# A change to a kernel

A Trainium2 kernel in raw Bass. Each change is traced through the code before it is run; then its result is given, and at the end why.

## The inputs

From the reference program:

~~~python
kernel_name = 'mk_gnn_resnorm_d2_gnn_r32_3bb84b'
~~~

The reference program's inputs, by name, type and shape:

~~~text
x: float32 [256, 768]
src: int32 [4096]
dst: int32 [4096]
L0_gnn_W1: float32 [768, 6144]
L0_gnn_a_src1: float32 [8, 768]
L0_gnn_a_dst1: float32 [8, 768]
L0_gnn_b1: float32 [6144]
L0_gnn_W2: float32 [6144, 768]
L0_gnn_a_src2: float32 [1, 768]
L0_gnn_a_dst2: float32 [1, 768]
L0_gnn_b2: float32 [768]
L1_gnn_W1: float32 [768, 1024]
L1_gnn_a_src1: float32 [4, 256]
L1_gnn_a_dst1: float32 [4, 256]
L1_gnn_b1: float32 [1024]
L1_gnn_g1: float32 [1024]
L1_gnn_be1: float32 [1024]
L1_gnn_Wr1: float32 [768, 1024]
L1_gnn_br1: float32 [1024]
L1_gnn_W2: float32 [1024, 768]
L1_gnn_a_src2: float32 [1, 768]
L1_gnn_a_dst2: float32 [1, 768]
L1_gnn_b2: float32 [768]
L1_gnn_g2: float32 [768]
L1_gnn_be2: float32 [768]
L1_gnn_Wr2: float32 [1024, 768]
L1_gnn_br2: float32 [768]
~~~

## The kernel

This version passes the check below. Parts that the changes do not touch are left out, as marked.

~~~python
from contextlib import ExitStack
import concourse.bass as bass
from concourse import mybir
ALU = mybir.AluOpType
ACT = mybir.ActivationFunctionType
F32 = mybir.dt.float32
F32R = mybir.dt.float32r
BF16 = mybir.dt.bfloat16
I32 = mybir.dt.int32
P = 128
N = 256
NT = N // P
D = 768
KD = D // P
H0 = 8
H1, C1 = 4, 256
HC = H1 * C1
KH = HC // P
E = 4096
ET = E // P
BANK = 512
SLOPE = 0.2
EPS = 1e-5
FAR = -1.0e30
CH = KD
# ... lines 26 to 29 left out
A_CONV2, A_GAT1A, A_GAT1B, A_GAT2 = H0, H0 + 1, H0 + 2, H0 + 3
HH = H1 // 2
HW = HH * C1
def block1_plan():
    plan = []
# ... lines 35 to 38 left out
    def group(what, part, k, width, who, slots, used):
        nonlocal pool, dve
        g = group.n % RG
        group.n += 1
        loads[g] += 1
        free = free_at[g]
        for m, (slot, need) in enumerate(zip(slots, used)):
            if who == "dve":
                dve += 1
            else:
                pool += 1
            plan.append(dict(what=what, part=part, k=k + m, width=width, raw_group=g, raw_at=m * width,
                             first=m == 0, chunks=len(slots), free=free, full=16 * loads[g],
                             ring_at=slot * width, used=need, who=who,
                             lo=dve if who == "dve" else pool, n=used0 + len(plan)))
        free_at[g] = (who, dve if who == "dve" else pool)
    group.n = 0
    slots_w = CH * D // HW
    wide = 4 * KD
    for i in range(0, wide, 3):
        slots, needs = [], []
        for j in range(i, i + 3):
            slots.append(j % slots_w)
            if j < slots_w:
                needs.append(used0 - CH + (HW * (j + 1) - 1) // D + 1)
# ... lines 64 to 81 stand in the diff
              b1_W2, b1_as2, b1_ad2, b1_b2, b1_g2, b1_be2, b1_Wr2, b1_br2, out):
    plan = block1_plan()
    wide_chunks = 2 * KD
    ctx = ExitStack()
    with ctx:
        def sb(name, shape, dt=F32):
            return ctx.enter_context(nc.sbuf_tensor(name, shape, dt))
        def sem(name):
            return ctx.enter_context(nc.semaphore(name))
        x_sb = sb("x_sb", [P, NT, D])
        xT_hi = sb("xT_hi", [P, KD, N], F32R)
        xT_lo = sb("xT_lo", [P, KD, N], F32R)
        counts = sb("counts", [P, NT, N])
        far = sb("far", [P, NT, N])
        ident = sb("ident", [P, P])
# ... lines 97 to 104 left out
        hs = sb("hs", [P, NT * HC])
# ... lines 106 to 109 left out
        zT_hi = sb("zT_hi", [P, KH, N], F32R)
        zT_lo = sb("zT_lo", [P, KH, N], F32R)
        z = sb("z", [P, KH * N])
        am = sb("am", [P, H1, NT, N])
        e1 = sb("e1", [P, H1, NT, N])
        e2 = sb("e2", [P, H1, NT, N])
        b1_cols = sb("b1_cols", [P, H0 * KD])
        b1_rows = sb("b1_rows", [H0 * KD, P])
        rows_hc = sb("rows_hc", [P, 4, HC])
        rows_d = sb("rows_d", [P, 4, D])
        S = 2 * H1
# ... lines 121 to 128 left out
        zsum = sb("zsum", [P, S])
        rz = sb("rz", [P, S])
        stats = sb("stats", [P, NT, 2, 6])
        mv = sb("mv", [P, NT, 2])
        ve = sb("ve", [P, NT])
        rstd = sb("rstd", [P, NT])
        half = sb("half", [P, 1])
# ... lines 136 to 138 left out
        per_home = ET // len(hot_homes)
        def hot(t, which):
            at = ((t % per_home) * 2 + which) * N
            return hot_homes[t // per_home][:, at:at + N]
        iota_i = hs[:, 0:N].bitcast(I32)
        ps = ctx.enter_context(nc.psum_tensor("ps", [P, 8 * BANK], F32))
# ... lines 145 to 150 stand in the diff
        lo_by = {"pool": sem("lo_pool"), "dve": sem("lo_dve")}
        chunk_used = sem("chunk_used")
        x_loaded = sem("x_loaded")
        b2_loaded = sem("b2_loaded")
        edges_loaded = sem("edges_loaded")
        b1_loaded = sem("b1_loaded")
        rows_loaded = sem("rows_loaded")
# ... lines 158 to 175 left out
        h_lo_done = sem("h_lo_done")
# ... lines 177 to 184 left out
        exps_done = sem("exps_done")
        emax_done = sem("emax_done")
        p_done = sem("p_done")
        rz_done = sem("rz_done")
        norm_done = sem("norm_done")
# ... lines 190 to 198 left out
        nat_done = sem("nat_done")
        biased = sem("biased")
        stats_done = sem("stats_done")
        aggr_done = sem("aggr_done")
        ve_done = sem("ve_done")
        rstd_done = sem("rstd_done")
        norm1 = sem("norm1")
        norm2 = sem("norm2")
        x1_done = sem("x1_done")
        x1T_ps = sem("x1T_ps")
        x1T_hi_done = sem("x1T_hi_done")
        x1T_lo_done = sem("x1T_lo_done")
        r_added = sem("r_added")
        h1_done = sem("h1_done")
        h1T_ps = sem("h1T_ps")
        h1T_hi_done = sem("h1T_hi_done")
# ... lines 215 to 220 stand in the diff
        def slot_hi(c):
            return ring_hi[:, c * D:(c + 1) * D]
        def slot_lo(c):
            return ring_lo[:, c * D:(c + 1) * D]
        def raw_chunk(c):
            return raw[:, c // 2, (c % 2) * D:(c % 2 + 1) * D]
        def split_hi(eng, p, c, reused=True):
            if c % 2 == 0:
                eng.wait_ge(raw_full[c // 2], 16 * p + 16)
            if reused:
                eng.wait_ge(chunk_used, CH * p + c - CH + 1)
            eng.activation(slot_hi(c), raw_chunk(c), ACT.Copy).then_inc(hi_done, 1)
        def split_lo(eng, p, c):
            eng.wait_ge(hi_done, CH * p + c + 1)
            eng.tensor_tensor(slot_lo(c), raw_chunk(c), slot_hi(c).bitcast(F32), ALU.subtract)\
               .then_inc(lo_by["pool" if c < POOL_CH else "dve"], 1)
        def split_hi1(eng, q):
            if q["first"]:
                eng.wait_ge(raw_full[q["raw_group"]], q["full"])
            eng.wait_ge(chunk_used, q["used"])
            w = q["width"]
            eng.activation(ring_hi[:, q["ring_at"]:q["ring_at"] + w],
                           raw[:, q["raw_group"], q["raw_at"]:q["raw_at"] + w], ACT.Copy)\
               .then_inc(hi_done, 1)
        def split_lo1(eng, q):
            eng.wait_ge(hi_done, q["n"] + 1)
            w = q["width"]
            eng.tensor_tensor(ring_lo[:, q["ring_at"]:q["ring_at"] + w],
                              raw[:, q["raw_group"], q["raw_at"]:q["raw_at"] + w],
                              ring_hi[:, q["ring_at"]:q["ring_at"] + w].bitcast(F32), ALU.subtract)\
               .then_inc(lo_by[q["who"]], 1)
        def is_gat1(a):
            return isinstance(a, int) and a in (A_GAT1A, A_GAT1B)
        def heads_of(a):
            return HH if is_gat1(a) else 1
        def first_head(a):
            return HH * (a - A_GAT1A) if is_gat1(a) else 0
        def feat(t, a, i):
            if is_gat1(a):
                at = i * HC + (a - A_GAT1A) * HW
                return t[:, at:at + HW]
            return t[:, i * D:(i + 1) * D]
# ... lines 263 to 270 left out
        def s_at(a, k):
            return (a - A_GAT1A) * BANK + k * N if is_gat1(a) else S_AT
        def elu_at(h, q):
            if isinstance(h, int) and h == 0:
                return ELU_AT[(q + 1) % 3]
            return ELU_AT[q]
        def heads_before(a):
# ... lines 278 to 283 stand in the diff
        @block.sync
        def _(sp):
            w1 = b0_W1.rearrange("(k p) (h c) -> p k h c", p=P, c=D)
            w2 = b0_W2.rearrange("(h k p) c -> p h k c", p=P, k=KD)
            def load(p, g, view):
# ... lines 289 to 302 left out
            sp.dma_start(x_sb[:, :, :], x.rearrange("(t p) c -> p t c", p=P)).then_inc(x_loaded, 16)
# ... lines 304 to 327 left out
        def _(pool):
# ... lines 329 to 334 left out
            pool.memset(half[:, :], -0.5).then_inc(consts, 1)
            for c in range(POOL_CH):
                split_lo(pool, 0, c)
            def features_lo(a):
                for i in range(NT):
                    pool.wait_ge(h_hi_done, 2 * a + i + 1)
                    pool.tensor_tensor(feat(h_lo, a, i), feat(hs, a, i), feat(h_hi, a, i).bitcast(F32),
                                       ALU.subtract).then_inc(h_lo_done, 1)
# ... lines 343 to 353 left out
            for i in range(NT):
                pool.tensor_tensor(x_sb[:, i, :], x_sb[:, i, :], rows_d[:, 3, :], ALU.add).then_inc(xb_done, 1)
            with pool.Fori(1, H0) as h:
                head(h)
            def inverse_root(n, i):
                pool.wait_ge(ve_done, NT * n + i + 1)
                pool.tensor_tensor(rstd[:, i:i + 1], ve[:, i:i + 1], half[:, :], ALU.pow).then_inc(rstd_done, 1)
# ... lines 361 to 387 stand in the diff
                    inverse_root(n, i)
        @block.scalar
        def _(act):
            def load_att(n, a_src, a_dst, width, reused=True):
                if reused:
# ... lines 393 to 403 left out
            act.activation(rstd[:, 0:1], half[:, :], ACT.Exp).then_inc(table_loaded, 1)
            for b in range(3):
                act.wait_ge(xT_ps, b + 1)
                act.activation(xT_hi[:, 2 * b:2 * b + 2, :].rearrange("p k n -> p (k n)"),
                               ps[:, (5 + b) * BANK:(6 + b) * BANK], ACT.Copy).then_inc(xT_hi_done, 1)
            for c in range(CH):
                split_hi(act, 0, c, reused=False)
            act.dma_start(rows_d[:, 3, :], b0_b2.partition_broadcast(P)).then_inc(b2_loaded, 16)
            def features_copy(a, chunks):
                act.wait_ge(chunk_used, chunks)
# ... lines 414 to 419 left out
            def exps(a):
                act.wait_ge(bias_done, 2 * a + 2)
                for k in range(first_head(a), first_head(a) + heads_of(a)):
                    for i in range(NT):
                        c = 2 * k + i
                        act.activation(e1[:, k, i, :], am[:, k, i, :], ACT.Exp, bias=bias1[:, c:c + 1])\
                           .then_inc(exps_done, 1)
                        act.activation(e2[:, k, i, :], am[:, k, i, :], ACT.Exp, bias=bias2[:, c:c + 1],
                                       scale=SLOPE).then_inc(exps_done, 1)
            def weights_hi(a):
                for k in range(heads_of(a)):
                    act.wait_ge(pT_ps, heads_before(a) + k + 1)
                    at = pT_at(a, k)
                    act.activation(pT_hi[:, first_head(a) + k, :, :].rearrange("p j n -> p (j n)"),
                                   ps[:, at:at + 2 * N], ACT.Copy).then_inc(pT_hi_done, 1)
# ... lines 435 to 483 left out
            for n, v in enumerate((b1_b1, b1_g1, b1_be1, b1_br1)):
                act.dma_start(rows_hc[:, n, :], v.partition_broadcast(P)).then_inc(rows_loaded, 16)
            for n, v in enumerate((b1_b2, b1_g2, b1_be2)):
                act.dma_start(rows_d[:, n, :], v.partition_broadcast(P)).then_inc(rows_loaded, 16)
# ... lines 488 to 492 left out
            act.wait_ge(h_lo_done, 2)
            features_copy(1, 2 * CH)
            act.wait_ge(b1_ready, 1)
            elu(0, first=True)
            features_hi(1)
            softmax_and_elu(1)
            with act.Fori(2, H0 - 1) as h:
                head(h)
# ... lines 501 to 563 stand in the diff
                return ((0, BANK, 0), (BANK, D, BANK)) if i == 0 else ((0, N, D), (N, D, 2 * BANK))
            def product(at, i, lhs_hi, lhs_lo, w_hi, w_lo, start, stop, bank2_wait=None):
                last = None
                for n, (a, b) in enumerate(three(lhs_hi, lhs_lo, w_hi, w_lo)):
                    for lo, hi, to in pieces(i):
                        if to == 2 * BANK and n == 0 and bank2_wait is not None:
                            pe.wait_ge(*bank2_wait)
                        last = pe.matmul(ps[:, at + to:at + to + hi - lo], a, b[:, lo:hi],
# ... lines 572 to 581 left out
            def project_chunk(p, h, c, loop=False):
                chunk(p, c)
                for i in range(NT):
                    wait = (z_done, 6 * h - 4) if c == 0 and i == 1 and loop else None
                    last = product(PROJ, i, node_tile(xT_hi, c, i), node_tile(xT_lo, c, i),
                                   slot_hi(c), slot_lo(c), c == 0, c == CH - 1, wait)
                last.then_inc(chunk_used, 1)
            def accumulate(p, h, c, last_head=False):
# ... lines 590 to 592 left out
                for i in range(NT):
                    last = product(ACC, i, node_tile(zT_hi, c, i), node_tile(zT_lo, c, i),
                                   slot_hi(c), slot_lo(c), False, last_head and c == CH - 1)
                last.then_inc(chunk_used, 1)
            def scores(a):
                pe.wait_ge(a_src_done, before(a) + 2 * heads_of(a))
                for k in range(heads_of(a)):
                    for j in range(NT):
                        c, at = 2 * (first_head(a) + k) + j, s_at(a, k) + j * P
                        last = pe.transpose(ps[:, at:at + P], a_s[:, c:c + 1].to_broadcast([P, P]), ident[:, :])
# ... lines 603 to 613 stand in the diff
                pe.wait_ge(h_lo_done, 2 * h + 2)
                pe.wait_ge(pT_lo_done, h + 1)
                for q in range(3):
                    if elu_at(h, q) == ELU_AT[0] and isinstance(h, int) and h == 0:
                        pe.wait_ge(hs_done, 4)
                    for c in range(2):
                        ch = (2 * q + c) * P
                        at = elu_at(h, q) + c * N
                        for j in range(NT):
                            f = [feat(t, 0, j)[:, ch:ch + P] for t in (h_hi, h_lo)]
                            for n, (a, b) in enumerate(three(*f, pT_hi[:, 0, j, :], pT_lo[:, 0, j, :])):
                                last = pe.matmul(ps[:, at:at + N], a, b,
                                                 start=c == 0 and j == 0 and n == 0,
                                                 stop=j == NT - 1 and n == PASSES - 1, skip_group_check=True)
                    last.then_inc(agg_done, 1)
            def aggregate(a):
                pe.wait_ge(h_lo_done, 2 * a + 2)
                pe.wait_ge(pT_lo_done, heads_before(a) + 1)
                for i in range(NT):
                    for j in range(NT):
                        w = [t[:, 0, j, i * P:(i + 1) * P] for t in (pT_hi, pT_lo)]
                        for n, (l, r) in enumerate(three(*w, feat(h_hi, a, j), feat(h_lo, a, j))):
                            for lo, hi in ((0, BANK), (BANK, D)):
                                last = pe.matmul(ps[:, NAT_AT[i] + lo:NAT_AT[i] + hi], l, r[:, lo:hi],
                                                 start=j == 0 and n == 0, stop=j == NT - 1 and n == PASSES - 1)
                    last.then_inc(nat_done, 1)
# ... lines 640 to 693 left out
                accumulate(PHASES - 1, H0 - 1, c, last_head=True)
            pe.wait_ge(z_done, 6 * H0)
            scores(A_CONV2)
            weights(A_CONV2)
            aggregate(A_CONV2)
# ... lines 699 to 707 stand in the diff
                for i in range(NT):
                    to = at + i * HC + q["part"] * HW
                    for n, (a, b) in enumerate(three(node_tile(xT_hi, k, i), node_tile(xT_lo, k, i),
                                                     ring_hi[:, w:w + HW], ring_lo[:, w:w + HW])):
                        last = pe.matmul(ps[:, to:to + HW], a, b, start=k == 0 and n == 0,
                                         stop=k == KD - 1 and n == PASSES - 1)
                last.then_inc(chunk_used, 1)
            def narrow_product(q, at):
                pe.wait_ge(lo_by[q["who"]], q["lo"])
                k, w = q["k"], q["ring_at"]
# ... lines 718 to 740 stand in the diff
                for i in range(NT):
                    for k in range(HH):
                        for j in range(NT):
                            f = [feat(t, a, j)[:, k * C1:(k + 1) * C1] for t in (h_hi, h_lo)]
                            w = [t[:, first_head(a) + k, j, i * P:(i + 1) * P] for t in (pT_hi, pT_lo)]
                            for n, (l, r) in enumerate(three(*w, *f)):
                                to = i * HC + (a - A_GAT1A) * HW + k * C1
# ... lines 748 to 772 stand in the diff
                dve.wait_ge(xT_hi_done, b + 1)
                dve.tensor_tensor(xT_lo[:, 2 * b:2 * b + 2, :].rearrange("p k n -> p (k n)"),
                                  ps[:, (5 + b) * BANK:(6 + b) * BANK],
                                  xT_hi[:, 2 * b:2 * b + 2, :].rearrange("p k n -> p (k n)").bitcast(F32),
                                  ALU.subtract).then_inc(xT_lo_done, 1)
# ... lines 778 to 784 left out
            dve.tensor_copy(b1_cols[:, :], ps[:, 3 * BANK:3 * BANK + H0 * KD]).then_inc(b1_ready, 1)
# ... lines 786 to 811 left out
            def maxima(a):
                upto = before(a) + 2 * heads_of(a)
                first = first_head(a)
                small = slice(2 * first, 2 * (first + heads_of(a)))
                dve.wait_ge(a_dst_done, upto)
                dve.wait_ge(scores_bc, a + 1)
                dve.tensor_scalar(a_d2[:, small], a_d[:, small], SLOPE, None, ALU.mult).then_inc(slope_done, 1)
                for k in range(heads_of(a)):
                    for i in range(NT):
                        c = 2 * (first + k) + i
                        dve.tensor_tensor_reduce(am[:, first + k, i, :], ps[:, s_at(a, k):s_at(a, k) + N],
                                                 far[:, i, :], 1.0, -3.0e38, ALU.add, ALU.max, mx[:, c:c + 1])\
                           .then_inc(masked, 1)
                dve.wait_ge(masked, upto)
                dve.tensor_tensor(zc[:, small], mx[:, small], a_d[:, small], ALU.add).then_inc(top_done, 1)
                dve.wait_ge(top_done, a + 1)
                dve.scalar_tensor_tensor(mm[:, small], zc[:, small], SLOPE, zc[:, small], ALU.mult, ALU.max)\
                   .then_inc(m_done, 1)
                dve.wait_ge(m_done, a + 1)
                dve.tensor_tensor(bias1[:, small], a_d[:, small], mm[:, small], ALU.subtract).then_inc(bias_done, 1)
                dve.tensor_tensor(bias2[:, small], a_d2[:, small], mm[:, small], ALU.subtract).then_inc(bias_done, 1)
# ... lines 833 to 853 stand in the diff
                    at = pT_at(a, k)
                    g = first_head(a) + k
                    dve.tensor_tensor(pT_lo[:, g, :, :].rearrange("p j n -> p (j n)"), ps[:, at:at + 2 * N],
                                      pT_hi[:, g, :, :].rearrange("p j n -> p (j n)").bitcast(F32),
                                      ALU.subtract).then_inc(pT_lo_done, 1)
            def elu(h):
                for q in range(3):
                    pair = z[:, 2 * q * N:(2 * q + 2) * N]
                    dve.wait_ge(elu_exp, 6 * h + 2 * q + 2)
                    dve.tensor_scalar(pair, pair, 1.0, -1.0, ALU.min, ALU.add).then_inc(elu_neg, 1)
                    dve.wait_ge(elu_neg, 3 * h + q + 1)
                    for c in range(2):
                        t = 2 * q + c
                        dve.scalar_tensor_tensor(z[:, t * N:(t + 1) * N],
                                                 ps[:, elu_at(h, q) + c * N:elu_at(h, q) + (c + 1) * N],
                                                 b1_cols[:, bass.ds(KD * h + t, 1)], z[:, t * N:(t + 1) * N],
                                                 ALU.add, ALU.max).then_inc(z_done, 1)
# ... lines 871 to 873 left out
            def elu_lo(h, q):
                dve.wait_ge(z_hi_done, 3 * h + q + 1)
                hi = zT_hi[:, 2 * q:2 * q + 2, :].rearrange("p k n -> p (k n)")
# ... lines 877 to 882 left out
            for i in range(NT):
                dve.wait_ge(counted, i + 1)
                dve.tensor_copy(counts[:, i, :], ps[:, (6 + i) * BANK:(6 + i) * BANK + N]).then_inc(counts_copied, 1)
            dve.wait_ge(counts_copied, NT)
            for i in range(NT):
                loops = counts[:, i, i * P:(i + 1) * P]
                dve.tensor_tensor(loops, loops, ident[:, :], ALU.add).then_inc(counts_done, 1)
            dve.wait_ge(counts_done, NT)
            dve.tensor_scalar(far[:, :, :], counts[:, :, :], 0.0, FAR, ALU.is_equal, ALU.mult).then_inc(far_done, 1)
# ... lines 892 to 904 left out
            weights_lo(0)
            for c in range(POOL_CH, CH):
                split_lo(dve, 2, c)
            elu(0)
            softmax_and_elu(1)
# ... lines 910 to 1016 stand in the diff
                dve.tensor_scalar(x_sb[:, i, :], y[i], mv[:, i, 0:1], rstd[:, i:i + 1], ALU.subtract, ALU.mult)\
                   .then_inc(out_ready, 1)
INPUTS = ["x", "src", "dst"] \
    + ["L0_gnn_" + n for n in ("W1", "a_src1", "a_dst1", "b1", "W2", "a_src2", "a_dst2", "b2")] \
    + ["L1_gnn_" + n for n in ("W1", "a_src1", "a_dst1", "b1", "g1", "be1", "Wr1", "br1",
                               "W2", "a_src2", "a_dst2", "b2", "g2", "be2", "Wr2", "br2")]
def kernel(**inputs):
# ... lines 1024 to 1028 left out
    for name in INPUTS:
        a = np.ascontiguousarray(inputs[name])
        arrays[f"in_{name}"] = a
        args.append(nc.dram_tensor(f"in_{name}", a.shape, mybir.dt.from_np(a.dtype), kind="ExternalInput").ap())
# ... lines 1033 to 1036 left out
~~~

## The check

Each version is built for the chip and then run in the instruction-level simulator with its race detector on. The run must end, and the outputs must be finite and agree with the reference within bounds. A version can fail by a data race, a semaphore race, a deadlock, NaN or inf, wrong values, a read of memory that it has not written, or a refusal by the build. The simulator fills memory that was never written with NaN and refuses most reads of bytes that still belong to an earlier tile.

## Change 1, to the kernel above

~~~diff
--- before.py
+++ after.py
@@ -64,18 +64,19 @@
             else:
                 needs.append(used0 + j - slots_w + 1)
         half, k = divmod(i, KD)
-        group("W1" if half < 2 else "Wr1", half % 2, k, HW, "dve" if i == 2 * 3 else "pool", slots, needs)
+        group("W1" if half < 2 else "Wr1", half % 2, k, HW, "dve" if i in (6, 9) else "pool", slots, needs)
     for i in range(0, 2 * KH, 2):
         slots, needs = [], []
         for j in (i, i + 1):
-            slots.append(j % CH)
+            slot = (j + 4) % CH
+            slots.append(slot)
             if j < CH:
-                lo, hi = D * j // HW, (D * (j + 1) - 1) // HW
+                lo, hi = D * slot // HW, (D * (slot + 1) - 1) // HW
                 needs.append(used0 + max(max(m for m in range(wide) if m % slots_w == v)
                                          for v in range(lo, hi + 1)) + 1)
             else:
                 needs.append(used0 + wide + j - CH + 1)
-        group("W2" if i < KH else "Wr2", 0, i % KH, D, "dve" if i in (2, 6) else "pool", slots, needs)
+        group("W2" if i < KH else "Wr2", 0, i % KH, D, "dve" if i in (6, 10) else "pool", slots, needs)
     return plan
 def build_gnn(nc, x, src, dst, b0_W1, b0_as1, b0_ad1, b0_b1, b0_W2, b0_as2, b0_ad2, b0_b2,
               b1_W1, b1_as1, b1_ad1, b1_b1, b1_g1, b1_be1, b1_Wr1, b1_br1,
@@ -145,6 +146,8 @@
         PROJ, ACC = 0, 3 * BANK
         S_AT, T_AT = 6 * BANK, 7 * BANK
         NAT_AT = [0, 6 * BANK]
+        X1T_AT = [3 * BANK, 4 * BANK, 5 * BANK]
+        H1T_AT = [4 * BANK, 6 * BANK, 5 * BANK, 7 * BANK]
         ELU_AT = [2 * BANK, 6 * BANK, 7 * BANK]
         raw_full = [sem(f"raw_full{g}") for g in range(RG)]
         hi_done = sem("hi_done")
@@ -215,6 +218,7 @@
         h1T_lo_done = sem("h1T_lo_done")
         r2_added = sem("r2_added")
         shifted = sem("shifted")
+        wr2_tile = sem("wr2_tile")
         out_ready = sem("out_ready")
         stored = sem("stored")
         block = ctx.enter_context(nc.Block())
@@ -278,6 +282,8 @@
             return a if not isinstance(a, int) or a <= A_GAT1A else a + min(a - A_GAT1A, 2) * (HH - 1)
         def before(a):
             return 2 * heads_before(a)
+        def scaled_late(a):
+            return isinstance(a, int) and a >= A_CONV2
         PASSES = 3
         def three(hi_a, lo_a, hi_b, lo_b):
             return ((hi_a, hi_b), (hi_a, lo_b), (lo_a, hi_b))
@@ -361,27 +367,27 @@
             mine = [q for q in plan if q["who"] == "pool"]
             wide = [q for q in mine if q["width"] == HW]
             narrow = [q for q in mine if q["width"] == D]
-            for q in wide[:3]:
+            for q in wide[:6]:
                 split_lo1(pool, q)
             features_lo(A_CONV2)
-            for q in wide[3:6]:
+            for i in range(NT):
+                inverse_root(0, i)
+            for q in wide[6:9]:
                 split_lo1(pool, q)
-            for i in range(NT):
-                inverse_root(0, i)
             features_lo(A_GAT1A)
-            for q in wide[6:12]:
+            for q in wide[9:12]:
                 split_lo1(pool, q)
             features_lo(A_GAT1B)
             for q in wide[12:]:
                 split_lo1(pool, q)
-            for q in narrow[:4]:
+            for q in narrow[:3]:
                 split_lo1(pool, q)
             for i in range(NT):
                 inverse_root(1, i)
-            for q in narrow[4:6]:
+            for q in narrow[3:10]:
                 split_lo1(pool, q)
             features_lo(A_GAT2)
-            for q in narrow[6:]:
+            for q in narrow[10:]:
                 split_lo1(pool, q)
             for n in (2, 3):
                 for i in range(NT):
@@ -501,63 +507,56 @@
             head(H0 - 1, last=True)
             act.wait_ge(xb_done, NT)
             act.dma_start(rows_d[:, 3, :], b1_br2.partition_broadcast(P)).then_inc(rows_loaded, 16)
-            for q in plan[:3]:
-                split_hi1(act, q)
+            def chunks_hi(first, end):
+                for q in plan[first:end]:
+                    split_hi1(act, q)
+            chunks_hi(0, 6)
             features_copy(A_CONV2, CH * PHASES)
             features_hi(A_CONV2)
             load_att(A_GAT1A, b1_as1.rearrange("h c -> (h c)"), b1_ad1.rearrange("h c -> (h c)"), HC)
             exps(A_CONV2)
-            for q in plan[3:5]:
-                split_hi1(act, q)
             weights_hi(A_CONV2)
-            for q in plan[5:9]:
-                split_hi1(act, q)
-            for i in range(NT):
-                act.wait_ge(x1T_ps, i + 1)
-                at = ACC + 2 * i * BANK
-                act.activation(xT_hi[:, :, i * P:(i + 1) * P],
-                               ps[:, at:at + D].rearrange("p (k n) -> p k n", n=P), ACT.Copy)\
-                   .then_inc(x1T_hi_done, 1)
-            for q in plan[9:13]:
-                split_hi1(act, q)
+            chunks_hi(6, 9)
+            for b in range(KD // 2):
+                act.wait_ge(x1T_ps, b + 1)
+                act.activation(xT_hi[:, 2 * b:2 * b + 2, :].rearrange("p k n -> p (k n)"),
+                               ps[:, X1T_AT[b]:X1T_AT[b] + 2 * N], ACT.Copy).then_inc(x1T_hi_done, 1)
+            chunks_hi(9, 14)
             features_copy(A_GAT1A, plan[KD - 1]["n"] + 1)
+            chunks_hi(14, 15)
             features_hi(A_GAT1A)
-            for q in plan[13:16]:
-                split_hi1(act, q)
+            chunks_hi(15, 19)
             exps(A_GAT1A)
             features_copy(A_GAT1B, plan[2 * KD - 1]["n"] + 1)
+            chunks_hi(19, 21)
+            weights_hi(A_GAT1A)
+            chunks_hi(21, 22)
             features_hi(A_GAT1B)
-            for q in plan[16:20]:
-                split_hi1(act, q)
-            weights_hi(A_GAT1A)
-            exps(A_GAT1B)
+            chunks_hi(22, 25)
             act.wait_ge(a_dst_done, before(A_GAT2))
             for half_at, v in ((0, b1_as2), (1, b1_ad2)):
                 act.dma_start(att[:, half_at * D:(half_at + 1) * D], v[0:1, :].partition_broadcast(P))\
                    .then_inc(att_loaded, 16)
-            for q in plan[20:24]:
-                split_hi1(act, q)
+            exps(A_GAT1B)
+            chunks_hi(25, 26)
             weights_hi(A_GAT1B)
-            for q in plan[24:30]:
-                split_hi1(act, q)
-            for i in range(NT):
-                act.wait_ge(h1T_ps, i + 1)
-                at = 4 * BANK + i * HC
-                act.activation(zT_hi[:, :, i * P:(i + 1) * P],
-                               ps[:, at:at + HC].rearrange("p (k n) -> p k n", n=P), ACT.Copy)\
-                   .then_inc(h1T_hi_done, 1)
-            for q in plan[30:34]:
-                split_hi1(act, q)
+            chunks_hi(26, 30)
+            def h1_hi(b):
+                act.wait_ge(h1T_ps, b + 1)
+                act.activation(zT_hi[:, 2 * b:2 * b + 2, :].rearrange("p k n -> p (k n)"),
+                               ps[:, H1T_AT[b]:H1T_AT[b] + 2 * N], ACT.Copy).then_inc(h1T_hi_done, 1)
+            h1_hi(0)
+            h1_hi(1)
+            chunks_hi(30, 31)
+            h1_hi(2)
+            h1_hi(3)
+            chunks_hi(31, 37)
             features_copy(A_GAT2, plan[4 * KD + KH - 1]["n"] + 1)
+            chunks_hi(37, 38)
             features_hi(A_GAT2)
-            for q in plan[34:36]:
-                split_hi1(act, q)
+            chunks_hi(38, 40)
             exps(A_GAT2)
-            for q in plan[36:38]:
-                split_hi1(act, q)
             weights_hi(A_GAT2)
-            for q in plan[38:]:
-                split_hi1(act, q)
         @block.tensor
         def _(pe):
             def pieces(i):
@@ -603,11 +602,15 @@
                 last.then_inc(scores_bc, 1)
             def weights(a):
                 for k in range(heads_of(a)):
-                    pe.wait_ge(norm_done, before(a) + 2 * (k + 1))
+                    if scaled_late(a):
+                        pe.wait_ge(p_done, before(a) + 2 * (k + 1))
+                    else:
+                        pe.wait_ge(norm_done, before(a) + 2 * (k + 1))
+                    t = e2 if scaled_late(a) else am
                     for j in range(NT):
                         for i in range(NT):
                             at = pT_at(a, k) + j * N + i * P
-                            last = pe.transpose(ps[:, at:at + P], am[:, first_head(a) + k, i, j * P:(j + 1) * P],
+                            last = pe.transpose(ps[:, at:at + P], t[:, first_head(a) + k, i, j * P:(j + 1) * P],
                                                 ident[:, :])
                     last.then_inc(pT_ps, 1)
             def aggregate_T(h):
@@ -699,9 +702,10 @@
             for i in range(NT):
                 pe.wait_ge(x1_done, i + 1)
                 for k in range(KD):
-                    at = ACC + 2 * i * BANK + k * P
+                    at = X1T_AT[k // 2] + k % 2 * N + i * P
                     last = pe.transpose(ps[:, at:at + P], x_sb[:, i, k * P:(k + 1) * P], ident[:, :])
-                last.then_inc(x1T_ps, 1)
+                    if i == NT - 1 and k % 2 == 1:
+                        last.then_inc(x1T_ps, 1)
             def wide_product(q, at):
                 pe.wait_ge(lo_by[q["who"]], q["lo"])
                 k, w = q["k"], q["ring_at"]
@@ -718,23 +722,19 @@
                 for i in range(NT):
                     last = product(at, i, node_tile(zT_hi, k, i), node_tile(zT_lo, k, i),
                                    ring_hi[:, w:w + D], ring_lo[:, w:w + D], k == 0, k == KH - 1)
-                last.then_inc(chunk_used, 1)
-            pe.wait_ge(x1T_lo_done, NT)
+                    if q is plan[-1]:
+                        last.then_inc(wr2_tile, 1)
+                if q is not plan[-1]:
+                    last.then_inc(chunk_used, 1)
             w1a, w1b, wr1a, wr1b = (plan[n * KD:(n + 1) * KD] for n in range(4))
             for q in w1a:
+                if q["k"] % 2 == 0:
+                    pe.wait_ge(x1T_lo_done, q["k"] // 2 + 1)
                 wide_product(q, 0)
             for q in w1b:
-                if q["k"] == 4:
+                if q["k"] == 2:
                     scores(A_GAT1A)
                 wide_product(q, 0)
-            for q in wr1a:
-                wide_product(q, 4 * BANK)
-            for q in wr1b:
-                if q["k"] == 0:
-                    weights(A_GAT1A)
-                if q["k"] == 1:
-                    scores(A_GAT1B)
-                wide_product(q, 4 * BANK)
             def aggregate_half(a):
                 pe.wait_ge(h_lo_done, 2 * a + 2)
                 pe.wait_ge(pT_lo_done, heads_before(a) + HH)
@@ -748,25 +748,39 @@
                                 last = pe.matmul(ps[:, to:to + C1], l, r, start=k == 0 and j == 0 and n == 0,
                                                  stop=j == NT - 1 and n == PASSES - 1, skip_group_check=True)
                     last.then_inc(nat_done, 1)
-            aggregate_half(A_GAT1A)
-            weights(A_GAT1B)
-            aggregate_half(A_GAT1B)
-            for i in range(NT):
-                pe.wait_ge(h1_done, i + 1)
-                for k in range(KH):
-                    at = 4 * BANK + i * HC + k * P
-                    last = pe.transpose(ps[:, at:at + P], z[:, i * HC + k * P:i * HC + (k + 1) * P], ident[:, :])
-                last.then_inc(h1T_ps, 1)
-            pe.wait_ge(h1T_lo_done, NT)
-            for q in plan[4 * KD:4 * KD + KH]:
-                narrow_product(q, 0)
+            for q in wr1a:
+                if q["k"] == 2:
+                    weights(A_GAT1A)
+                if q["k"] == 4:
+                    scores(A_GAT1B)
+                wide_product(q, 4 * BANK)
+            for q in wr1b:
+                if q["k"] == 1:
+                    aggregate_half(A_GAT1A)
+                    weights(A_GAT1B)
+                if q["k"] == 2:
+                    aggregate_half(A_GAT1B)
+                wide_product(q, 4 * BANK)
+            for half_at in range(2):
+                for i in range(NT):
+                    pe.wait_ge(h1_done, NT * half_at + i + 1)
+                    for k in range(half_at * KH // 2, (half_at + 1) * KH // 2):
+                        at = H1T_AT[k // 2] + k % 2 * N + i * P
+                        last = pe.transpose(ps[:, at:at + P], z[:, i * HC + k * P:i * HC + (k + 1) * P], ident[:, :])
+                        if i == NT - 1 and k % 2 == 1:
+                            last.then_inc(h1T_ps, 1)
+                for q in plan[4 * KD + half_at * KH // 2:4 * KD + (half_at + 1) * KH // 2]:
+                    if q["k"] % 2 == 0:
+                        pe.wait_ge(h1T_lo_done, q["k"] // 2 + 1)
+                    narrow_product(q, 0)
             for q in plan[4 * KD + KH:]:
                 if q["k"] == 2:
                     scores(A_GAT2)
-                if q["k"] == 6:
+                if q["k"] == 4:
                     weights(A_GAT2)
+                if q["k"] == 5:
+                    aggregate(A_GAT2)
                 narrow_product(q, 3 * BANK)
-            aggregate(A_GAT2)
         @block.vector
         def _(dve):
             def input_lo(b):
@@ -833,21 +847,26 @@
             def normalise(a):
                 for k in range(heads_of(a)):
                     g = first_head(a) + k
-                    dve.wait_ge(exps_done, 2 * before(a) + 4 * (k + 1))
-                    dve.tensor_tensor(e1[:, g, :, :], e1[:, g, :, :], e2[:, g, :, :], ALU.max)\
-                       .then_inc(emax_done, 1)
-                    dve.wait_ge(emax_done, heads_before(a) + k + 1)
+                    for i in range(NT):
+                        dve.wait_ge(exps_done, 2 * before(a) + 4 * k + 2 * (i + 1))
+                        dve.tensor_tensor(e1[:, g, i, :], e1[:, g, i, :], e2[:, g, i, :], ALU.max)\
+                           .then_inc(emax_done, 1)
                     for i in range(NT):
                         c = 2 * g + i
+                        dve.wait_ge(emax_done, before(a) + 2 * k + i + 1)
                         dve.scalar_tensor_tensor(e2[:, g, i, :], e1[:, g, i, :], 1.0, counts[:, i, :], ALU.mult,
                                                  ALU.mult, accum_out=zsum[:, c:c + 1]).then_inc(p_done, 1)
-                    dve.wait_ge(p_done, before(a) + 2 * (k + 1))
-                    dve.reciprocal(rz[:, 2 * g:2 * g + 2], zsum[:, 2 * g:2 * g + 2]).then_inc(rz_done, 1)
-                    dve.wait_ge(rz_done, heads_before(a) + k + 1)
-                    for i in range(NT):
-                        c = 2 * g + i
-                        dve.tensor_scalar(am[:, g, i, :], e2[:, g, i, :], rz[:, c:c + 1], None,
-                                          ALU.mult).then_inc(norm_done, 1)
+                if scaled_late(a):
+                    return
+                inverse_sums(a)
+                dve.wait_ge(rz_done, a + 1)
+                for i in range(NT):
+                    dve.tensor_scalar(am[:, 0, i, :], e2[:, 0, i, :], rz[:, i:i + 1], None,
+                                      ALU.mult).then_inc(norm_done, 1)
+            def inverse_sums(a):
+                dve.wait_ge(p_done, before(a) + 2 * heads_of(a))
+                small = slice(2 * first_head(a), 2 * (first_head(a) + heads_of(a)))
+                dve.reciprocal(rz[:, small], zsum[:, small]).then_inc(rz_done, 1)
             def weights_lo(a):
                 for k in range(heads_of(a)):
                     dve.wait_ge(pT_hi_done, heads_before(a) + k + 1)
@@ -910,107 +929,150 @@
             with dve.Fori(2, H0) as h:
                 split_lo(dve, 2 * h, POOL_CH)
                 softmax_and_elu(h, phase=2 * h)
+            def layer_mean(n, i, parts):
+                dve.wait_ge(stats_done, parts)
+                dve.bn_aggr(mv[:, i, :], stats[:, i, :, :]).then_inc(aggr_done, 1)
+                dve.wait_ge(aggr_done, NT * n + i + 1)
+                dve.tensor_scalar(ve[:, i:i + 1], mv[:, i, 1:2], EPS, None, ALU.add).then_inc(ve_done, 1)
             def layer_stats(n, i, t, width):
                 part = width // 2
                 for s in range(2):
                     dve.bn_stats(stats[:, i, s, :], t[:, s * part:(s + 1) * part]).then_inc(stats_done, 1)
-                dve.wait_ge(stats_done, 2 * (NT * n + i + 1))
-                dve.bn_aggr(mv[:, i, :], stats[:, i, :, :]).then_inc(aggr_done, 1)
-                dve.wait_ge(aggr_done, NT * n + i + 1)
-                dve.tensor_scalar(ve[:, i:i + 1], mv[:, i, 1:2], EPS, None, ALU.add).then_inc(ve_done, 1)
+                layer_mean(n, i, 2 * (NT * n + i + 1))
             mine = [q for q in plan if q["who"] == "dve"]
             both_dots(A_CONV2)
             maxima(A_CONV2)
             normalise(A_CONV2)
             weights_lo(A_CONV2)
+            inverse_sums(A_CONV2)
             for q in mine[:3]:
                 split_lo1(dve, q)
             y = [z[:, i * D:(i + 1) * D] for i in range(NT)]
             dve.wait_ge(xb_done, NT)
+            dve.wait_ge(rz_done, A_CONV2 + 1)
             for i in range(NT):
                 dve.wait_ge(nat_done, i + 1)
-                dve.tensor_tensor(y[i], ps[:, NAT_AT[i]:NAT_AT[i] + D], x_sb[:, i, :], ALU.add).then_inc(biased, 1)
+                dve.scalar_tensor_tensor(y[i], ps[:, NAT_AT[i]:NAT_AT[i] + D], rz[:, i:i + 1], x_sb[:, i, :],
+                                         ALU.mult, ALU.add).then_inc(biased, 1)
                 dve.wait_ge(biased, i + 1)
                 layer_stats(0, i, y[i], D)
             for i in range(NT):
                 dve.wait_ge(rstd_done, i + 1)
                 dve.tensor_scalar(x_sb[:, i, :], y[i], mv[:, i, 0:1], rstd[:, i:i + 1], ALU.subtract, ALU.mult)\
                    .then_inc(x1_done, 1)
-            for i in range(NT):
-                dve.wait_ge(x1T_hi_done, i + 1)
-                at = ACC + 2 * i * BANK
-                dve.tensor_tensor(xT_lo[:, :, i * P:(i + 1) * P], ps[:, at:at + D].rearrange("p (k n) -> p k n", n=P),
-                                  xT_hi[:, :, i * P:(i + 1) * P].bitcast(F32), ALU.subtract).then_inc(x1T_lo_done, 1)
+            for b in range(KD // 2):
+                dve.wait_ge(x1T_hi_done, b + 1)
+                hi = xT_hi[:, 2 * b:2 * b + 2, :].rearrange("p k n -> p (k n)")
+                dve.tensor_tensor(xT_lo[:, 2 * b:2 * b + 2, :].rearrange("p k n -> p (k n)"),
+                                  ps[:, X1T_AT[b]:X1T_AT[b] + 2 * N], hi.bitcast(F32), ALU.subtract)\
+                   .then_inc(x1T_lo_done, 1)
+            for q in mine[3:6]:
+                split_lo1(dve, q)
             both_dots(A_GAT1A)
             maxima(A_GAT1A)
+            normalise(A_GAT1A)
             both_dots(A_GAT1B)
-            normalise(A_GAT1A)
+            maxima(A_GAT1B)
             weights_lo(A_GAT1A)
-            maxima(A_GAT1B)
+            inverse_sums(A_GAT1A)
             normalise(A_GAT1B)
+            dve.wait_ge(rows_loaded, 16 * 8)
+            def columns(half_at):
+                return slice(half_at * HW, (half_at + 1) * HW)
+            def residual(half_at):
+                dve.wait_ge(chunk_used, plan[(3 + half_at) * KD - 1]["n"] + 1)
+                dve.wait_ge(h_lo_done, 2 * (A_GAT1A + half_at) + 2)
+                for i in range(NT):
+                    at = 4 * BANK + i * HC + half_at * HW
+                    dve.tensor_tensor(hs[:, at - 4 * BANK:at - 4 * BANK + HW], ps[:, at:at + HW],
+                                      rows_hc[:, 3, columns(half_at)], ALU.add).then_inc(r_added, 1)
+            y1 = [z[:, i * HC:(i + 1) * HC] for i in range(NT)]
+            def biased_half(half_at, i):
+                a = A_GAT1A + half_at
+                dve.wait_ge(nat_done, 2 * NT + i + 1 - NT * (1 - half_at))
+                for k in range(first_head(a), first_head(a) + HH):
+                    dve.scalar_tensor_tensor(y1[i][:, k * C1:(k + 1) * C1],
+                                             ps[:, i * HC + k * C1:i * HC + (k + 1) * C1],
+                                             rz[:, 2 * k + i:2 * k + i + 1], rows_hc[:, 0, k * C1:(k + 1) * C1],
+                                             ALU.mult, ALU.add).then_inc(biased, 1)
+                dve.wait_ge(biased, NT + HH * (NT * half_at + i + 1))
+                dve.bn_stats(stats[:, i, half_at, :], y1[i][:, columns(half_at)]).then_inc(stats_done, 1)
+            dve.wait_ge(rz_done, A_GAT1A + 1)
+            biased_half(0, 0)
+            biased_half(0, 1)
             weights_lo(A_GAT1B)
-            dve.wait_ge(rows_loaded, 16 * 8)
-            dve.wait_ge(chunk_used, plan[4 * KD - 1]["n"] + 1)
-            dve.wait_ge(h_lo_done, 2 * A_GAT1B + 2)
-            for i in range(NT):
-                dve.tensor_tensor(hs[:, i * HC:(i + 1) * HC], ps[:, 4 * BANK + i * HC:4 * BANK + (i + 1) * HC],
-                                  rows_hc[:, 3, :], ALU.add).then_inc(r_added, 1)
-            y1 = [z[:, i * HC:(i + 1) * HC] for i in range(NT)]
-            for i in range(NT):
-                dve.wait_ge(nat_done, 2 * NT + i + 1)
-                dve.tensor_tensor(y1[i], ps[:, i * HC:(i + 1) * HC], rows_hc[:, 0, :], ALU.add).then_inc(biased, 1)
-                dve.wait_ge(biased, NT + i + 1)
-                layer_stats(1, i, y1[i], HC)
-            dve.wait_ge(r_added, NT)
-            for i in range(NT):
-                dve.scalar_tensor_tensor(y1[i], y1[i], mv[:, i, 0:1], rows_hc[:, 1, :], ALU.subtract, ALU.mult)\
-                   .then_inc(norm1, 1)
-                dve.wait_ge(norm1, i + 1)
-                dve.wait_ge(rstd_done, NT + i + 1)
-                dve.scalar_tensor_tensor(y1[i], y1[i], rstd[:, i:i + 1], rows_hc[:, 2, :], ALU.mult, ALU.add)\
-                   .then_inc(norm2, 1)
-                dve.wait_ge(norm2, i + 1)
-                dve.scalar_tensor_tensor(y1[i], y1[i], 0.0, hs[:, i * HC:(i + 1) * HC], ALU.max, ALU.add)\
-                   .then_inc(h1_done, 1)
-            for q in mine[3:5]:
-                split_lo1(dve, q)
-            for i in range(NT):
-                dve.wait_ge(h1T_hi_done, i + 1)
-                at = 4 * BANK + i * HC
-                dve.tensor_tensor(zT_lo[:, :, i * P:(i + 1) * P], ps[:, at:at + HC].rearrange("p (k n) -> p k n", n=P),
-                                  zT_hi[:, :, i * P:(i + 1) * P].bitcast(F32), ALU.subtract).then_inc(h1T_lo_done, 1)
+            inverse_sums(A_GAT1B)
+            residual(0)
+            dve.wait_ge(rz_done, A_GAT1B + 1)
+            for i in range(NT):
+                biased_half(1, i)
+                layer_mean(1, i, 3 * NT + i + 1)
+            def h1_half(half_at):
+                cols = columns(half_at)
+                for i in range(NT):
+                    dve.scalar_tensor_tensor(y1[i][:, cols], y1[i][:, cols], mv[:, i, 0:1], rows_hc[:, 1, cols],
+                                             ALU.subtract, ALU.mult).then_inc(norm1, 1)
+                for i in range(NT):
+                    dve.wait_ge(norm1, NT * half_at + i + 1)
+                    dve.wait_ge(rstd_done, NT + i + 1)
+                    dve.scalar_tensor_tensor(y1[i][:, cols], y1[i][:, cols], rstd[:, i:i + 1],
+                                             rows_hc[:, 2, cols], ALU.mult, ALU.add).then_inc(norm2, 1)
+                dve.wait_ge(r_added, NT * (half_at + 1))
+                for i in range(NT):
+                    dve.wait_ge(norm2, NT * half_at + i + 1)
+                    dve.scalar_tensor_tensor(y1[i][:, cols], y1[i][:, cols], 0.0,
+                                             hs[:, i * HC + half_at * HW:i * HC + (half_at + 1) * HW],
+                                             ALU.max, ALU.add).then_inc(h1_done, 1)
+            def h1_lo(b):
+                dve.wait_ge(h1T_hi_done, b + 1)
+                hi = zT_hi[:, 2 * b:2 * b + 2, :].rearrange("p k n -> p (k n)")
+                dve.tensor_tensor(zT_lo[:, 2 * b:2 * b + 2, :].rearrange("p k n -> p (k n)"),
+                                  ps[:, H1T_AT[b]:H1T_AT[b] + 2 * N], hi.bitcast(F32), ALU.subtract)\
+                   .then_inc(h1T_lo_done, 1)
+            h1_half(0)
+            h1_lo(0)
+            h1_lo(1)
+            residual(1)
+            h1_half(1)
+            split_lo1(dve, mine[6])
+            h1_lo(2)
+            h1_lo(3)
+            split_lo1(dve, mine[7])
             shift = [rows_hc[:, i, 0:D] for i in range(NT)]
             for i in range(NT):
                 dve.tensor_tensor(shift[i], x_sb[:, i, :], rows_d[:, 2, :], ALU.add).then_inc(shifted, 1)
             dve.wait_ge(shifted, NT)
             for i in range(NT):
                 dve.tensor_tensor(shift[i], shift[i], rows_d[:, 3, :], ALU.add).then_inc(shifted, 1)
-            for q in mine[5:]:
+            for q in mine[8:]:
                 split_lo1(dve, q)
             both_dots(A_GAT2)
             maxima(A_GAT2)
             normalise(A_GAT2)
             weights_lo(A_GAT2)
+            inverse_sums(A_GAT2)
             dve.wait_ge(shifted, 2 * NT)
-            dve.wait_ge(chunk_used, plan[-1]["n"] + 1)
-            dve.wait_ge(h_lo_done, 2 * A_GAT2 + 2)
-            for i in range(NT):
-                dve.tensor_tensor(feat(hs, A_GAT2, i), ps[:, 3 * BANK + i * D:3 * BANK + (i + 1) * D],
-                                  shift[i], ALU.add).then_inc(r2_added, 1)
+            dve.wait_ge(rz_done, A_GAT2 + 1)
             for i in range(NT):
                 dve.wait_ge(nat_done, 3 * NT + i + 1)
-                dve.tensor_tensor(y[i], ps[:, NAT_AT[i]:NAT_AT[i] + D], rows_d[:, 0, :], ALU.add).then_inc(biased, 1)
-                dve.wait_ge(biased, 2 * NT + i + 1)
+                dve.scalar_tensor_tensor(y[i], ps[:, NAT_AT[i]:NAT_AT[i] + D], rz[:, i:i + 1], rows_d[:, 0, :],
+                                         ALU.mult, ALU.add).then_inc(biased, 1)
+                dve.wait_ge(biased, NT + 2 * H1 + i + 1)
                 layer_stats(2, i, y[i], D)
-            dve.wait_ge(r2_added, NT)
             for i in range(NT):
                 dve.scalar_tensor_tensor(y[i], y[i], mv[:, i, 0:1], rows_d[:, 1, :], ALU.subtract, ALU.mult)\
                    .then_inc(norm1, 1)
-                dve.wait_ge(norm1, NT + i + 1)
+            for i in range(NT):
+                dve.wait_ge(norm1, 2 * NT + i + 1)
                 dve.wait_ge(rstd_done, 2 * NT + i + 1)
-                dve.scalar_tensor_tensor(y[i], y[i], rstd[:, i:i + 1], feat(hs, A_GAT2, i), ALU.mult, ALU.add)\
+                dve.scalar_tensor_tensor(y[i], y[i], rstd[:, i:i + 1], shift[i], ALU.mult, ALU.add)\
                    .then_inc(norm2, 1)
-                dve.wait_ge(norm2, NT + i + 1)
+            for i in range(NT):
+                dve.wait_ge(norm2, 2 * NT + i + 1)
+                dve.wait_ge(wr2_tile, i + 1)
+                dve.tensor_tensor(y[i], ps[:, 3 * BANK + i * D:3 * BANK + (i + 1) * D], y[i], ALU.add)\
+                   .then_inc(r2_added, 1)
+                dve.wait_ge(r2_added, i + 1)
                 layer_stats(3, i, y[i], D)
             for i in range(NT):
                 dve.wait_ge(rstd_done, 3 * NT + i + 1)
~~~

### Trace

1. Hunks in diff order.
- Plan: wide groups 6 and 9 go to dve. Narrow slots become `(j + 4) % CH`. Narrow groups 6 and 10 go to dve.
- New bank tables `X1T_AT` (3, 4, 5) and `H1T_AT` (4, 6, 5, 7), new semaphore `wr2_tile`, new `scaled_late`.
- Pool: `split_lo1` slices regrouped, `inverse_root(0, i)` moved earlier.
- ACT: `chunks_hi` ranges regrouped, x1T and h1T copies done per bank.
- PE: `weights` transposes `e2` for late layers. x1T and h1T are filled bank by bank. Scores, weights and aggregates are interleaved with wr1a, wr1b and Wr2. The last chunk increments `wr2_tile` once per i.
- DVE: `normalise` is split per i, `inverse_sums` added, scaling by `rz` after aggregation, residual and h1 done by halves, Wr2 output added last.

2. Plan. `slots_w` = 6·768/512 = 9, wide = 24, narrow = 16, total 40.
- Narrow j=0 has slot 4, covering wide slots 6..7, whose last users are 15 and 16; need 17.
- j=1 needs 18, j=2 needs 20, j=3 needs 21, j=4 needs 23, j=5 needs 24.
- j=6 reuses j=0's slot and needs 25. Each need equals the last reader plus one, and PE consumes in plan order.

3. Owners.
- DVE has 6..11, 30, 31, 34, 35. It runs `mine[:3]` = 6..8, `mine[3:6]` = 9..11, then 30, 31, then 34, 35.
- Pool has 0..5, 12..29, 32, 33, 36..39. Its slices 6, 3, 3, rest, then 3, 7, 2 cover them in order. The `lo` counts match.

4. Does the regrouping deadlock?
- `chunks_hi(9, 14)` needs used0+1..5, which w1a gives.
- Chunk 18 needs w1b k=3, behind `scores(A_GAT1A)`. That needs the dots on features ACT has already copied.
- Chunk 24 needs 17, i.e. wr1a k=4, behind `scores(A_GAT1B)`. Its features were copied before `chunks_hi(19, 21)`.
- `weights_hi(A_GAT1B)` needs PE past wr1b k=0 and `exps(A_GAT1B)`, which comes earlier on ACT.
- Chunk 27 needs 21, i.e. wr1b k=2 behind `aggregate_half(A_GAT1B)`. DVE reaches `weights_lo(A_GAT1B)` after `biased_half(0, ...)`, which needs only nat_done 3 and 4.
- Pool's `inverse_root(1)` follows chunk 26 (need 20), already free.
- Chunk 36 needs 31, whose lo is `mine[6]`, run straight after `h1_half(1)`; chunk 30's hi precedes `h1_hi(2)`.
- Chunk 39 needs 34 (Wr2 k=1), before `scores(A_GAT2)`. No cycle appears. The value of RG is left out; the raw releases seen follow plan order.

5. Counts.
- `emax_done` is now two per head, and the wait `before(a) + 2 * k + i + 1` agrees.
- `exps_done` is two per (k, i). `rz_done` is one per a: 9, 10, 11, 12 for the late layers.
- `biased`: 2, then 2 each for four halves, making 10; GAT2 waits 11 and 12.
- `stats_done`: 4 after layer 0, 5..8 in layer 1, with `layer_mean` at 7 and 8; layer 2 waits 10 and 12.
- `norm1` and `norm2` reach 4, then wait 5 and 6. `nat_done` waits 3, 4, 5, 6, 7, 8. All close.

6. Is postponed normalisation valid? `zsum` is per destination partition. The aggregate has destinations on partitions, so `rz[:, i:i + 1]`, or `2 * k + i` for heads, scales the right row. `e2` is complete at `p_done`. The next ACT write of `e2[0]` follows `weights_hi`, which waited for the transposes. The early heads still write `am` before `norm_done`. Values close.

7. X1T banks. Transposes put (k, i) at bank 3 + k//2, offset (k%2)·256 + i·128, and increment only after i=1, k odd. ACT reads bank 3 while PE writes bank 4. w1a writes banks 0 and 2; w1b writes banks 1 and 3 after `x1T_lo_done` 3. Closed.

8. H1T banks. Banks 4 and 6 hold Wr1 half 0, and `residual(0)` reads them before `h1_half(0)` signals. Banks 5 and 7 are read by `residual(1)` before `h1_half(1)`. W2 products use banks 0..2, whose aggregates were consumed before h1_done. Closed.

9. GAT1 weights are moved earlier. `pT_at` is left out. In the passing order, wr1a and wr1b filled banks 4..7 without waiting on pT, so GAT1A's pT lies in 0..3. If it includes bank 3, the copy of GAT1B features would be unordered with it; banks 0 and 2 would be clean. Nothing printed decides this.

10. The last Wr2 product. `narrow_product(q, 3 * BANK)` calls `product(at, i, ...)`, with pieces `((0, BANK, 0), (BANK, D, BANK)) if i == 0 else ((0, N, D), (N, D, 2 * BANK))`.
- i=0 writes columns 1536..2047 (bank 3) and 2048..2303 (first half of bank 4).
- i=1 writes 2304..2559 (second half of bank 4) and 2560..3071 (bank 5).
- Bank 4 is therefore shared by both tiles.

11. Who reads it, and when? PE runs `last.then_inc(wr2_tile, 1)` inside the i loop, so the count is 1 when only tile 0 is finished. DVE does `dve.wait_ge(wr2_tile, i + 1)` and reads `ps[:, 3 * BANK + i * D:3 * BANK + (i + 1) * D]`. At i=0 that is 1536..2303, including bank 4. At that moment PE goes on to i=1, whose first piece writes bank 4, columns 256..511, on all 128 partitions, in each of three passes.

12. Does anything order the two?
- PE's i=1 matmuls wait for nothing from DVE; `narrow_product` waits only on `lo_by` before both tiles.
- DVE's other waits (`norm2`, `rstd_done`, `nat_done`) come from before or beside the product.
- The removed `dve.wait_ge(chunk_used, plan[-1]["n"] + 1)` covered both tiles.

13. Do disjoint columns save it? The Trainium skill's PSUM page states that a TensorE write and a VectorE read of one bank × quadrant collide even at disjoint columns, and tells authors to guard by bank. The bytes do not overlap, so only a bank-level view objects.

14. Do other per-tile signals share this? `aggregate` increments per i, but NAT_AT is banks 0, 1 and 6, 7. `aggregate_half` uses banks 0, 2 or 1, 3. Those tiles have separate banks; only `wr2_tile` straddles one.

15. Weighing: deadlock, counts, ring reuse and values close. The remaining fault is bank 4, read by DVE for tile 0 while PE may write tile 1, with no order between them. DVE may reach that read late, after its layer statistics, so a check by actual time could miss it; a check of ordering by bank would not. The forecast is a data race by PSUM bank conflict.

Verdict before the run: it fails with a data race (chance of passing: 36 in 100).

### Result

The version failed with a data race.

~~~text
PsumBankConflict: PSUM bank conflict (core 0): DVE READ(ps) and the earlier PE WRITE(ps) both use PSUM bank 4, partitions 0-31, and nothing orders them: the earlier instruction is PE instruction #2066 and engine DVE is only synchronized with PE instructions through #2061.
Prior Instruction I-2264 :  PE Matmult out=[dt.float32@ps_set+2304:[[4096, 128], [1, 256]]] in=[dt.float32r@ring_hi_set+768:[[4608, 128], [1, 256]], dt.float32r@zT_lo_set+1920:[[2048, 128], [1, 128]]] start_tensor_calc=False stop_tensor_calc=True tile_size=(128, 128) tile_position=(0, 0) 
Current Instruction I-2939 : DVE TensorTensor wait:S[wr2_tile]>=1 out=[dt.float32@z_set:[[2048, 128], [1, 768]]] in=[dt.float32@ps_set+1536:[[4096, 128], [1, 768]], dt.float32@z_set:[[2048, 128], [1, 768]]] op=AluOpType.add  update:S[r2_added]++1
~~~

## Trying a fix

Steps 10 to 12 found this fault. PE instruction #2066, at `ps` column 2304, is tile 1's third-pass write to bank 4. DVE reads 768 columns from 1536 after `wr2_tile>=1`, synchronized only through #2061. The repair tried here is to make DVE's first read wait for both tiles.

~~~diff
--- before.py
+++ after.py
@@ -1070,5 +1070,5 @@
             for i in range(NT):
                 dve.wait_ge(norm2, 2 * NT + i + 1)
-                dve.wait_ge(wr2_tile, i + 1)
+                dve.wait_ge(wr2_tile, NT)
                 dve.tensor_tensor(y[i], ps[:, 3 * BANK + i * D:3 * BANK + (i + 1) * D], y[i], ALU.add)\
                    .then_inc(r2_added, 1)
~~~

`wr2_tile` is incremented once per tile of the last product, so it reaches exactly NT = 2, and the second increment follows tile 1's last matmul. Both DVE reads then follow every write to bank 4. PE's last product waits only for `lo_by`, whose DVE split was issued earlier, so no cycle appears. The late residual add and the postponed scaling stay. The remaining risk is a fault in the final statistics or in the values, which this stop hid. Chance of passing: 90 in 100.

The patched version passed the check.

The run confirms that waiting for both increments orders both DVE reads behind every write to bank 4; a chip was not run. The patch cures the fault. It gives up tile 0's addition and statistics beside tile 1's product. Splitting tile 0's read, so that only its bank 4 part waits for the second increment, would keep some overlap. The forecast says "whose DVE split was issued earlier"; `plan[-1]` is chunk 39, which Pool splits.

## Why change 1 failed

The deciding rule, from the message and the Trainium skill's PSUM page, is that order is owed per bank and quadrant, even for disjoint columns. Before the change, the `chunk_used` wait for `plan[-1]` stood in front of DVE's first read of the product and covered both tiles. The page measures a TensorE write against a VectorE read as `PSUM_COLLISION` with wrong data, so a chip is harmed whenever the two overlap in time (not run).

The trace in hindsight. The forecast was right, by the right cause. Steps 10 to 12 decided it, and step 13 supplied the bank-level rule. Step 1 misstates one move: on Pool, six `split_lo1` calls and `features_lo(A_CONV2)` precede `inverse_root(0, i)` both before and after the change, so it was not moved earlier; nothing rests on this. Step 9 rested on the left-out `pT_at`, and step 4 noted that the value of RG is left out. The patched version keeps those orders unchanged and passed, so the simulator settles step 9's possible bank 3 conflict and step 4's doubt about raw releases for its check; the chip was not run.

To carry over. When a completion signal is split per output tile, work out each tile's PSUM banks: if two tiles share a bank and quadrant, the reader of the first must be ordered against the writes of the second, either by waiting for them or by making them wait for it, even though their columns are disjoint.
